# A change to a kernel

A Trainium2 kernel in Tile. Each change is traced through the code before it is run; then its result is given, and at the end why.

## The inputs

From the reference program:

~~~python
kernel_name = 'mk_hybrid_d1_jaxref_r4_895a68'
~~~

The reference program's inputs, by name, type and shape:

~~~text
L0_attn_a_x: float32 [2, 2048, 256]
L0_attn_a_wq: float32 [256, 256]
L0_attn_a_wk: float32 [256, 256]
L0_attn_a_wv: float32 [256, 256]
L0_attn_a_wo: float32 [256, 256]
L0_attn_b_Wqk: float32 [256, 512]
L0_attn_b_bqk: float32 [512]
L0_attn_b_Wgate: float32 [256, 16]
L0_attn_b_bgate: float32 [16]
L0_attn_b_Wproj: float32 [256, 256]
L0_attn_b_bproj: float32 [256]
L0_ffn_gate_w: float32 [8, 256]
L0_ffn_w1: float32 [8, 256, 256]
L0_ffn_w2: float32 [8, 256, 256]
~~~

## The kernel

This version passes the check below. Parts that the changes do not touch are left out, as marked.

~~~python
from contextlib import ExitStack
import concourse.bass as bass
import concourse.tile as tile
from concourse import mybir
from concourse._compat import with_exitstack
F32 = mybir.dt.float32
I32 = mybir.dt.int32
BF16 = mybir.dt.bfloat16
AF = mybir.ActivationFunctionType
ALU = mybir.AluOpType
AX = mybir.AxisListType
PSUM = bass.MemoryType.PSUM
DRAM = bass.MemoryType.DRAM
P = 128
B, S, D = 2, 2048, 256
N = B * S
NT = N // P
GT = 4
NG = NT // GT
GW = GT * P
BG = NG // B
NC = D // P
H, HD = 16, 16
HW = HD + 1
EPS_LN = 1e-5
EPS_ATTN = 1e-6
# ... lines 27 to 31 left out
PAD = 256
# ... lines 33 to 41 left out
TOK = D4 + D + H
ORDERED = {mybir.EngineType.PE, mybir.EngineType.Activation, mybir.EngineType.DVE, mybir.EngineType.Pool}
STEPS = [2.0 * 4.0**-i for i in range(13)] + [2.0**-24]
def _constants():
# ... lines 46 to 48 left out
    parts, first, two = {}, {}, {}
# ... lines 50 to 81 left out
    at, all_parts, cols = {}, [], 0
# ... lines 83 to 88 left out
        at[place] = (begin, cols - begin)
    return np.ascontiguousarray(np.concatenate(all_parts, 1)), at
@with_exitstack
def hybrid_kernel(ctx: ExitStack, tc: tile.TileContext, x, wq, wk, wv, wo, wqk, bqk, wgate, bgate, wproj, bproj,
                  gate_wt, w1t, w2t, consts, out, at):
    nc = tc.nc
    cpool = ctx.enter_context(tc.tile_pool(name="const", bufs=1))
# ... lines 96 to 102 left out
    def part(t, name):
        o, n = at[name]
        return t[:, o : o + n]
# ... lines 106 to 109 left out
    cst = constants(cpool, "parts", F32, nc.scalar)
    two = constants(cpool, "two", BF16, nc.gpsimd)
    def con(name):
        return part(cst, name)
    ident = con("ident")
# ... lines 115 to 117 left out
    xg = []
# ... lines 119 to 141 left out
        for to, n in ((0, C4), (C4, P - C4)):
# ... lines 143 to 147 left out
    nc.sync.dma_start(out=bt_sb[:, 0 : D4 + D], in_=bqk[C4 : 2 * D].partition_broadcast(P))
    nc.sync.dma_start(out=bt_sb[:, D4 + D : TOK], in_=bgate.partition_broadcast(P))
    bproj_sb = cpool.tile([P, D], F32, name="bproj_sb")
    nc.sync.dma_start(out=bproj_sb, in_=bproj.partition_broadcast(P))
    class Norm:
        def __init__(self, pool, xin):
            self.xin = xin
            self.stats = pool.tile([P, GT, 6], F32, name="ln_stats", tag="ln_stats")
            self.mv = pool.tile([P, GT, 2], F32, name="ln_mv", tag="ln_mv")
            self.rstd = pool.tile([P, GT], F32, name="ln_rstd", tag="ln_rstd")
        def measure(self, i):
            nc.vector.bn_stats(self.stats[:, i, :], self.xin[:, i, :])
            nc.vector.bn_aggr(self.mv[:, i, :], self.stats[:, i, :])
        def scale(self):
            nc.vector.tensor_scalar_add(self.rstd, self.mv[:, :, 1], EPS_LN)
            nc.gpsimd.tensor_tensor(self.rstd, self.rstd, con("neg_half"), ALU.pow)
        def apply(self, xn, i):
            nc.vector.tensor_scalar(xn[:, i, 0:D], self.xin[:, i, :], self.mv[:, i, 0:1], self.rstd[:, i : i + 1],
                                    ALU.subtract, ALU.mult)
    def layernorm(pool, xin, xn):
        norm = Norm(pool, xin)
        for i in range(GT):
            norm.measure(i)
        norm.scale()
        for i in range(GT):
            norm.apply(xn, i)
    def transposed(pool, psum, xn, copies=None):
        xnT = pool.tile([P, NC, GW], F32, name="xnT", tag="xnT")
        for c in range(NC):
            pt = psum.tile([P, GW], F32, name="xnT_ps", tag="mm")
            for i in range(GT):
                nc.tensor.transpose(pt[:, i * P : (i + 1) * P], xn[:, i, c * P : (c + 1) * P], ident)
            if c and copies is None:
                nc.vector.tensor_copy(xnT[:, c, :], pt)
# ... lines 182 to 200 stand in the diff
            fst = constants(one, "first", F32, nc.scalar)
            wk_sb, wq_sb, wv_sb, wo_sb = (weight(w, f"{n}_sb", D, nc.scalar, one)
                                          for w, n in ((wk, "wk"), (wq, "wq"), (wv, "wv"), (wo, "wo")))
            pool = st.enter_context(tc.tile_pool(name="la", bufs=2))
            spool = st.enter_context(tc.tile_pool(name="la_st", bufs=2))
            mm = st.enter_context(tc.tile_pool(name="la_mm", bufs=2, space=PSUM))
            sc = st.enter_context(tc.tile_pool(name="la_sc", bufs=1, space=PSUM))
            po = st.enter_context(tc.tile_pool(name="la_o", bufs=1, space=PSUM))
            pkv = st.enter_context(tc.tile_pool(name="la_kv", bufs=1, space=PSUM))
            nil = zeros[:, 0:1].to_broadcast([P, GW])
            vms = []
            for n in range(3):
# ... lines 213 to 362 stand in the diff
        for k in range(N, NROW, P):
            nc.sync.dma_start(out=rows[k : k + P, :], in_=zeros)
            nc.sync.dma_start(out=acc[k : k + P, :], in_=zeros[:, 0:D])
        acc_t = acc[0:N, :].rearrange("(g n p) d -> g p n d", p=P, n=GT)
        rows_t = rows[0:N, :].rearrange("(g n p) d -> g p n d", p=P, n=GT)
        pool = st.enter_context(tc.tile_pool(name=f"mr_{name}", bufs=1))
        score = pool.tile([P, 2, NT // 2, E], F32, name="score")
        class Route:
            def __init__(self, g, psum):
                self.g, self.psum = g, psum
                self.norm = Norm(pool, xg[g])
            def store(self):
                nc.sync.dma_start(out=acc_t[self.g], in_=xg[self.g])
            def normalize(self):
                self.xr = pool.tile([P, GT, XR], F32, name="xr", tag="xr")
                for i in range(GT):
                    self.norm.apply(self.xr, i)
            def transposes(self, copies=None):
                self.xnT = transposed(pool, self.psum, self.xr, copies)
            def logits(self):
                lt_ps = self.psum.tile([P, P], F32, name="lt_ps", tag="mm")
                for c in range(NC):
                    for i in range(GT):
                        nc.tensor.matmul(lt_ps[32 * i : 32 * i + 32, :], gate_sb[:, c, :],
                                         self.xnT[:, c, i * P : (i + 1) * P], start=(c == 0), stop=(c == NC - 1))
                self.lt = pool.tile([P, P], F32, name="lt", tag="lt")
                nc.scalar.copy(self.lt, lt_ps)
            def probabilities(self):
                l_ps = self.psum.tile([P, GT, 32], F32, name="l_ps", tag="mm")
                nc.tensor.transpose(l_ps.rearrange("p i r -> p (i r)"), self.lt, ident)
                l_ps = l_ps[:, :, 0:E]
                mx = pool.tile([P, GT], F32, name="r_max", tag="r_max")
                nc.vector.reduce_max(mx, l_ps, axis=AX.X)
                ex = pool.tile([P, GT, E], F32, name="r_exp", tag="r_exp")
                nc.vector.tensor_tensor(ex, l_ps, mx.unsqueeze(2).to_broadcast([P, GT, E]), ALU.subtract)
                nc.scalar.activation(ex, ex, AF.Exp)
                self.ex = ex
            def normalized(self):
                ex = self.ex
                sums = pool.tile([P, GT], F32, name="r_sum", tag="r_sum")
                nc.vector.reduce_sum(sums, ex, axis=AX.X)
                nc.vector.reciprocal(sums, sums)
                self.pr = pool.tile([P, GT, E], F32, name="probs", tag="probs")
                nc.vector.tensor_tensor(self.pr, ex, sums.unsqueeze(2).to_broadcast([P, GT, E]), ALU.mult)
                nc.gpsimd.tensor_copy(self.xr[:, :, D:XR], self.pr)
                nc.sync.dma_start(out=rows_t[self.g], in_=self.xr)
            def pairs(self):
                mine = self.pr.unsqueeze(3).to_broadcast([P, GT, E, E])
                theirs = self.pr.unsqueeze(2).to_broadcast([P, GT, E, E])
                bef = pool.tile([P, GT, 2, E, E], F32, name="bef", tag="bef")
                tie = pool.tile([P, GT, E, E], F32, name="tie", tag="tie")
                nc.vector.tensor_tensor(bef[:, :, 0], theirs, mine, ALU.is_gt)
                nc.vector.tensor_tensor(tie, theirs, mine, ALU.is_equal)
                nc.gpsimd.tensor_tensor(tie.rearrange("p i a b -> p i (a b)"), tie.rearrange("p i a b -> p i (a b)"),
                                        con("earlier").unsqueeze(1).to_broadcast([P, GT, E * E]), ALU.mult)
                nc.gpsimd.tensor_tensor(bef[:, :, 0], bef[:, :, 0], tie, ALU.add)
                nc.gpsimd.tensor_tensor(bef[:, :, 1], bef[:, :, 0], theirs, ALU.mult)
                self.bef = bef
            def ranks(self):
                both = pool.tile([P, GT, 2, E], F32, name="both", tag="both")
                nc.vector.reduce_sum(both, self.bef, axis=AX.X)
                rank, front = both[:, :, 0, :], both[:, :, 1, :]
                nc.vector.tensor_scalar(front, front, THRESHOLD, -16.0, ALU.is_ge, ALU.mult)
                nc.vector.scalar_tensor_tensor(rank, rank, 1.0, self.pr, ALU.add, ALU.subtract)
                g = self.g
# ... lines 428 to 450 stand in the diff
        with ExitStack() as st:
            pool = st.enter_context(tc.tile_pool(name=f"mx_{name}", bufs=2))
            one = st.enter_context(tc.tile_pool(name=f"mo_{name}", bufs=1))
            mm = st.enter_context(tc.tile_pool(name=f"mm_{name}", bufs=4, space=PSUM))
            yp = st.enter_context(tc.tile_pool(name=f"my_{name}", bufs=2, space=PSUM))
            sm = st.enter_context(tc.tile_pool(name=f"ms_{name}", bufs=2, space=PSUM))
            r_ps = sm.tile([P, 2, P], F32, name="r_ps", tag="sm")
            for h in range(2):
                nc.tensor.transpose(r_ps[:, h, :], score[:, h].rearrange("p t e -> p (t e)"), ident)
            R = one.tile([P, 2 * P], F32, name="R")
            nc.vector.tensor_copy(R, r_ps.rearrange("p h t -> p (h t)"))
            thr = one.tile([P, 1], F32, name="thr")
            nc.vector.memset(thr, -8.0)
            hit = one.tile([P, 2 * P], BF16, name="hit")
            steps = con("thirds").rearrange("p (i k) -> p i k", k=3)
            def total(cols, lhs, n=1):
                t_ps = sm.tile([P, n], F32, name="t_ps", tag="sm")
                nc.tensor.matmul(t_ps, lhs, cols, start=True, stop=True)
                return t_ps
            for i, d in enumerate(STEPS):
                cand = pool.tile([P, 3], F32, name="cand", tag="cand")
                nc.vector.tensor_scalar(cand, steps[:, i, :], thr, None, ALU.add)
                n_in = pool.tile([P, 3], BF16, name="n_in", tag="n_in")
                for k in range(3):
                    nc.vector.tensor_scalar(hit, R, cand[:, k : k + 1], None, ALU.is_ge, ALU.add,
# ... lines 476 to 479 left out
                nc.vector.tensor_scalar(got, cnt, float(CAP), None, ALU.is_ge, ALU.add, accum_out=up)
                nc.vector.scalar_tensor_tensor(thr, up, d, thr, ALU.mult, ALU.add)
            n_gt = one.tile([P, 1], BF16, name="n_gt")
            keep = one.tile([P, 2 * P], F32, name="keep")
            nc.vector.tensor_scalar(keep, R, thr, None, ALU.is_gt, ALU.add, accum_out=n_gt)
            eq = one.tile([P, 2 * P], F32, name="eq")
            nc.vector.tensor_scalar(eq, R, thr, None, ALU.is_equal)
            nil = zeros[:, 0:1].to_broadcast([P, 2 * P])
            run = one.tile([P, 2 * P], F32, name="run")
            last = one.tile([P, 2], BF16, name="last")
# ... lines 490 to 505 left out
            s_ps = sm.tile([P, 2, P], F32, name="s_ps", tag="sm")
            for h in range(2):
                nc.tensor.transpose(s_ps[:, h, :], run[:, h * P : (h + 1) * P], ident)
            slot = one.tile([P, 2 * P], I32, name="slot")
# ... lines 510 to 517 left out
            w_ps = [mm.tile([P, 2, 4, 16], F32, name=f"w_ps{q}", tag="mm") for q in range(2)]
# ... lines 519 to 564 left out
            for e in range(E):
# ... lines 566 to 577 left out
                for b in range(GT):
                    y_ps = yp.tile([P, D], F32, name="y_ps", tag="y")
# ... lines 580 to 584 left out
                    add = nc.gpsimd.indirect_dma_start(
# ... lines 586 to 589 left out
                    for other in added:
                        tc.add_manual_dep(add.ins, other.ins.name, landed, reason="sums of the expert before")
# ... lines 592 to 594 left out
    def windowed_attention(src, added, route):
        src_t = src[0:N, :].rearrange("(g n p) d -> g p n d", p=P, n=GT)
        with ExitStack() as st:
            one = st.enter_context(tc.tile_pool(name="wa_one", bufs=1))
            pool = st.enter_context(tc.tile_pool(name="wa", bufs=2))
            kpool = st.enter_context(tc.tile_pool(name="wa_k", bufs=2))
            mm = st.enter_context(tc.tile_pool(name="wa_mm", bufs=2, space=PSUM))
            sc = st.enter_context(tc.tile_pool(name="wa_sc", bufs=1, space=PSUM))
            pp = st.enter_context(tc.tile_pool(name="wa_pt", bufs=2, space=PSUM))
            vms = []
            for n in range(3):
                vm = one.tile([P, GT, 2, H4 // 2, 2, HD], F32, name=f"wvm{n}")
# ... lines 607 to 615 left out
            class Group:
                def __init__(self, g):
                    self.g, self.first = g, g % BG == 0
                    self.past = groups.get(g - 1)
                def begin(self):
                    self.norm = Norm(pool, xg[self.g])
                def normalize(self):
                    self.xn = pool.tile([P, GT, D], F32, name="wa_xn", tag="xn", bufs=1)
                    for i in range(GT):
                        self.norm.apply(self.xn, i)
                    nc.gpsimd.tensor_tensor(xg[self.g], xg[self.g], bproj_sb.unsqueeze(1).to_broadcast([P, GT, D]),
                                            ALU.add)
                def transposes(self):
                    self.xnT = transposed(pool, mm, self.xn, "ACT")
                    self.tk = kpool.tile([P, GT, TOK], F32, name="tk", tag="tk")
                    self.own = self.tk[:, :, D4 + C4 : D4 + D]
# ... lines 632 to 677 left out
                def gates_begin(self):
                    self.gl = gl = pool.tile([P, GT, H], F32, name="gl", tag="gl")
                    gm = pool.tile([P, GT], F32, name="gm", tag="gm")
                    logits = self.tk[:, :, D4 + D : TOK]
# ... lines 682 to 732 left out
            class Tile:
                def __init__(self, g, i):
                    self.g, self.i, self.t = g, i, (g % BG) * GT + i
                def scores(self):
                    i, t = self.i, self.t
                    kT, qm = groups[self.g].kT, groups[self.g].qm
                    tok = slice(i * P, (i + 1) * P)
# ... lines 740 to 747 left out
                    for n in range(2):
                        nc.tensor.matmul(sn[:, n].rearrange("p h c -> p (h c)"), ident_bf,
                                         mask_sb[:, on + n * 256 : on + n * 256 + 256], start=True, stop=False,
                                         skip_group_check=True)
                    nc.tensor.matmul(sb, ident_bf, mask_sb[:, ob : ob + 256], start=True, stop=False,
                                     skip_group_check=True)
# ... lines 754 to 766 left out
                    nc.tensor.matmul(sb, qm[96:P, 1, tok], kT[96:P, k0 - P : k0 + P], start=False, stop=True,
                                     skip_group_check=True)
                def maxima(self):
# ... lines 770 to 775 left out
                    self.den = pool.tile([P, H4], F32, name="wden", tag="wden")
# ... lines 777 to 784 left out
                def transpose(self, k):
                    o, w = ((0, 3), (3, 4), (7, 2))[k]
                    skip = max(0, 2 - self.t) if k == 0 else max(0, 1 - self.t) if k == 1 else 0
                    ps = pp.tile([P, w, P], F32, name="pt_ps", tag="pt")
                    for n in range(skip, w):
                        nc.tensor.transpose(ps[:, n, :], self.pr[:, (o + n) * P : (o + n + 1) * P], ident)
                    pt = pool.tile([P, w, P], F32, name="pt", tag=f"pt{k}")
                    nc.scalar.copy(pt[:, skip:w, :], ps[:, skip:w, :])
                    if k == 0:
                        self.pts = []
                    self.pts.append(pt)
# ... lines 796 to 803 left out
                def others(self):
                    og = groups[self.g].og
                    self.o_ps = pp.tile([P, 3, P], F32, name="wo_ps", tag="pt")
                    nc.tensor.transpose(self.o_ps[:, 1, :], og[:, self.i, 0:P], ident)
                    nc.tensor.transpose(self.o_ps[:, 2, :], self.cb, ident)
                    self.cT = pool.tile([P, 2, P], F32, name="cT", tag="cT")
                    nc.scalar.copy(self.cT, self.o_ps[:, 1:3, :])
                def values(self):
                    g, i, t, o_ps, pts = self.g, self.i, self.t, self.o_ps, self.pts
                    vb = groups[g].vb
                    def va(back):
                        n = g * GT + i - back
                        return vms[n // GT % 3][:, n % GT]
                    nc.tensor.transpose(o_ps[0:R4, 0, :], groups[g].og[:, i, P:D4], ident)
                    def weigh(pair, par, v, p, q, start):
                        nc.tensor.matmul(o_ps[R4 + 32 * pair : R4 + 32 * pair + 32, 0, q],
                                         v[:, par, pair].rearrange("p s e -> p (s e)"), p, start=start, stop=True,
                                         skip_group_check=True)
                    everyone = slice(0, P)
                    far = [(0, 2 - n, pts[0][:, n, :]) for n in range(3) if t >= 2 - n]
                    far += [(1, 1 - n, pts[1][:, n, :]) for n in range(2) if t >= 1 - n]
                    near = [(par, half) for par in range(2) for half in range(2)]
                    for k in range(5):
                        if k < len(far):
                            par, back, p = far[k]
                            weigh(0, par, va(back), p, everyone, k == 0)
                        if k < 4:
                            par, half = near[k]
                            q = slice(64 * half, 64 * half + 64)
                            for pair, pt in ((1, pts[1][:, 2 + par, q]), (2, pts[2][:, par, q])):
                                weigh(pair, par, va(0) if half else vb[:, i], pt, q, k == 0)
                    nc.vector.tensor_tensor(self.cT[:, 1, :], o_ps[:, 0, :], self.cT[:, 1, :], ALU.mult)
                def project(self):
                    y_ps = mm.tile([P, D], F32, name="pj_ps", tag="mm")
                    for c in range(NC):
                        nc.tensor.matmul(y_ps, self.cT[:, c, :], wproj_sb[:, c, :], start=(c == 0), stop=(c == NC - 1))
# ... lines 840 to 852 stand in the diff
                    last.transpose(0)
                    last.transpose(1)
                    last.coefficients()
                    call(groups, last.g, "sum_values", last.i)
                if i == 0:
                    call(groups, g, "softmax_begin")
                if now:
                    now.scores()
                if last:
                    last.transpose(2)
                if now:
                    now.maxima()
                    now.exponentials((2, 3))
                if i == 0:
                    call(groups, coming, "keys_before")
                    call(groups, g, "softmax_end")
                    if coming + 1 < NG:
                        groups[behind] = Group(behind)
                elif i == 1:
                    call(routes, past, "normalize")
                    call(routes, past - 1, "pairs")
                elif i == 2:
                    call(groups, coming, "gates_begin")
                    measure(groups, behind, 2, 3)
                    if behind in groups:
                        groups[behind].norm.scale()
                    call(routes, past - 1, "ranks")
                else:
                    call(groups, behind, "normalize")
                    call(groups, coming, "sum_scores", 0)
                    call(groups, coming, "sum_scores", 1)
                for n in ((0, 1), (2,), (3,), ())[i]:
                    call(groups, g, "weigh_values", n)
# ... lines 886 to 924 left out
            for g in range(NG):
                load = nc.sync.dma_start(out=xg[g], in_=src_t[g])
                for add in added:
                    tc.add_manual_dep(load.ins, add.ins.name, landed, reason="sums of the last expert")
            with tc.manual_schedule(engines=ORDERED):
# ... lines 930 to 949 left out
                last = None
                for g in range(NG):
                    for i in range(GT):
                        now = Tile(g, i)
                        slot(g, i, now, last)
                        last = now
# ... lines 956 to 961 left out
    with ExitStack() as st:
        route, rows, score = router(st, mid, "a")
        linear_attention(route)
        added = experts(mid, "a", rows, score)
    with ExitStack() as st:
        route, rows, score = router(st, out, "b")
        windowed_attention(mid, added, route)
        experts(out, "b", rows, score)
def kernel(**inputs):
# ... lines 971 to 976 left out
    consts, at = _constants()
# ... lines 978 to 985 left out
    arrays, args = {}, []
    for name, v in given.items():
        v = np.ascontiguousarray(v)
        arrays[f"in_{name}"] = v
        args.append(nc.dram_tensor(f"in_{name}", v.shape, mybir.dt.from_np(v.dtype), kind="ExternalInput").ap())
# ... lines 991 to 995 left out
~~~

## The check

Each version is built for the chip and then run in the instruction-level simulator with its race detector on. The run must end, and the outputs must be finite and agree with the reference within bounds. A version can fail by a data race, a semaphore race, a deadlock, NaN or inf, wrong values, a read of memory that it has not written, or a refusal by the build. The simulator fills memory that was never written with NaN and refuses most reads of bytes that still belong to an earlier tile. Tile gives a tile its slot at its first write; tiles of one tag take their slots in the order in which the code first writes them, while other ready work may be reordered; a deadlock over slots is found when the kernel is built.

## Change 1, to the kernel above

~~~diff
--- before.py
+++ after.py
@@ -182,19 +182,13 @@
             else:
                 nc.scalar.copy(xnT[:, c, :], pt)
         return xnT
-    class Queue:
-        def __init__(self):
-            self.items = []
-        def step(self):
-            while self.items:
-                try:
-                    next(self.items[0])
-                    return
-                except StopIteration:
-                    self.items.pop(0)
-        def flush(self):
-            while self.items:
-                self.step()
+    def call(of, g, name, *args):
+        if g in of:
+            getattr(of[g], name)(*args)
+    def measure(of, g, *tiles):
+        if g in of:
+            for i in tiles:
+                of[g].norm.measure(i)
     def linear_attention(route):
         with ExitStack() as st:
             one = st.enter_context(tc.tile_pool(name="la_one", bufs=1))
@@ -213,150 +207,237 @@
                 vm = one.tile([P, 544], F32, name=f"vm{n}")
                 nc.gpsimd.memset(vm, 0.0)
                 vms.append(vm)
-            def feature(dst, ps):
-                r = pool.tile([P, GW], F32, name="f_relu", tag="f_relu")
-                e = pool.tile([P, GW], F32, name="f_exp", tag="f_exp")
-                nc.scalar.activation(r, ps, AF.Relu)
-                nc.scalar.activation(e, ps, AF.Exp)
-                nc.vector.scalar_tensor_tensor(dst, e, 1.0, r, ALU.min, ALU.add)
-            def project(xnT, w, hf):
-                ps = mm.tile([P, GW], F32, name="qk_ps", tag="mm")
-                for c in range(NC):
-                    nc.tensor.matmul(ps, w[:, c, hf * P : (hf + 1) * P], xnT[:, c, :],
-                                     start=(c == 0), stop=(c == NC - 1))
-                return ps
-            zs = {}
-            def prepare(g):
-                xn = pool.tile([P, GT, D], F32, name="la_xn", tag="xn", bufs=1)
-                layernorm(pool, xg[g], xn)
-                xnT = transposed(pool, mm, xn)
-                yield
-                kT = pool.tile([P, 2, GW], F32, name="kT", tag="kT")
-                z = pool.tile([P, 2, GW], F32, name="z", tag="z", bufs=1)
-                zl = pool.tile([P, 2], F32, name="z_last", tag="z_last")
-                zs[g] = zl
-                for hf in range(2):
-                    feature(kT[:, hf, :], project(xnT, wk_sb, hf))
-                    init = 0.0 if g % BG == 0 else zs[g - 1][:, hf : hf + 1]
-                    nc.vector.tensor_tensor_scan(z[:, hf, :], kT[:, hf, :], nil, init, ALU.add, ALU.add)
-                nc.gpsimd.tensor_copy(zl, z[:, :, GW - 1])
-                yield
-                qT = pool.tile([P, 2, GW], F32, name="qT", tag="qT", bufs=1)
-                for hf in range(2):
-                    feature(qT[:, hf, :], project(xnT, wq_sb, hf))
-                    nc.gpsimd.tensor_tensor(z[:, hf, :], qT[:, hf, :], z[:, hf, :], ALU.mult)
-                yield
-                d_ps = mm.tile([P, P], F32, name="den_ps", tag="mm")
-                hr = part(fst, "head_rows").rearrange("p (h r) -> p h r", h=2)
-                for hf in range(2):
+            groups, routes = {}, {}
+            class Group:
+                def __init__(self, g):
+                    self.g = g
+                    self.norm = Norm(pool, xg[g])
+                def normalize(self):
+                    self.xn = pool.tile([P, GT, D], F32, name="la_xn", tag="xn", bufs=1)
                     for i in range(GT):
-                        nc.tensor.matmul(d_ps[32 * i : 32 * i + 32, :], hr[:, hf, :], z[:, hf, i * P : (i + 1) * P],
-                                         start=(hf == 0), stop=(hf == 1))
-                den = pool.tile([P, P], F32, name="den", tag="den")
-                nc.vector.tensor_scalar_add(den, d_ps, EPS_ATTN)
-                nc.vector.reciprocal(den, den)
-                yield
-                rh = part(fst, "row_heads").rearrange("p (i h c) -> p i h c", i=GT, h=2)
-                qd = pool.tile([P, 2, GW], F32, name="qd", tag="qd")
-                for hf in range(2):
-                    r_ps = mm.tile([P, GW], F32, name="rden_ps", tag="mm")
+                        self.norm.apply(self.xn, i)
+                def transposes(self):
+                    self.xnT = transposed(pool, mm, self.xn)
+                def project(self, w, hf):
+                    ps = mm.tile([P, GW], F32, name="qk_ps", tag="mm")
+                    for c in range(NC):
+                        nc.tensor.matmul(ps, w[:, c, hf * P : (hf + 1) * P], self.xnT[:, c, :],
+                                         start=(c == 0), stop=(c == NC - 1))
+                    r = pool.tile([P, GW], F32, name="f_relu", tag="f_relu")
+                    e = pool.tile([P, GW], F32, name="f_exp", tag="f_exp")
+                    nc.scalar.activation(r, ps, AF.Relu)
+                    nc.scalar.activation(e, ps, AF.Exp)
+                    return r, e
+                def feature(self, dst):
+                    r, e = self.begun
+                    nc.vector.scalar_tensor_tensor(dst, e, 1.0, r, ALU.min, ALU.add)
+                def keys(self, hf):
+                    if hf == 0:
+                        self.kT = pool.tile([P, 2, GW], F32, name="kT", tag="kT")
+                        self.z = pool.tile([P, 2, GW], F32, name="z", tag="z", bufs=1)
+                        self.zl = pool.tile([P, 2], F32, name="z_last", tag="z_last")
+                    self.begun = self.project(wk_sb, hf)
+                def key_sums(self, hf):
+                    self.feature(self.kT[:, hf, :])
+                    init = 0.0 if self.g % BG == 0 else groups[self.g - 1].zl[:, hf : hf + 1]
+                    nc.vector.tensor_tensor_scan(self.z[:, hf, :], self.kT[:, hf, :], nil, init, ALU.add, ALU.add)
+                    if hf == 1:
+                        nc.gpsimd.tensor_copy(self.zl, self.z[:, :, GW - 1])
+                def queries(self, hf):
+                    if hf == 0:
+                        self.qT = pool.tile([P, 2, GW], F32, name="qT", tag="qT", bufs=1)
+                    self.begun = self.project(wq_sb, hf)
+                def products(self, hf):
+                    self.feature(self.qT[:, hf, :])
+                    nc.gpsimd.tensor_tensor(self.z[:, hf, :], self.qT[:, hf, :], self.z[:, hf, :], ALU.mult)
+                def normalizers(self):
+                    d_ps = mm.tile([P, P], F32, name="den_ps", tag="mm")
+                    hr = part(fst, "head_rows").rearrange("p (h r) -> p h r", h=2)
+                    for hf in range(2):
+                        for i in range(GT):
+                            nc.tensor.matmul(d_ps[32 * i : 32 * i + 32, :], hr[:, hf, :],
+                                             self.z[:, hf, i * P : (i + 1) * P], start=(hf == 0), stop=(hf == 1))
+                    self.den = pool.tile([P, P], F32, name="den", tag="den")
+                    nc.vector.tensor_scalar_add(self.den, d_ps, EPS_ATTN)
+                    nc.vector.reciprocal(self.den, self.den)
+                def divide(self):
+                    rh = part(fst, "row_heads").rearrange("p (i h c) -> p i h c", i=GT, h=2)
+                    self.qd = qd = pool.tile([P, 2, GW], F32, name="qd", tag="qd")
+                    r_ps = [mm.tile([P, GW], F32, name="rden_ps", tag="mm") for _ in range(2)]
+                    for hf in range(2):
+                        for i in range(GT):
+                            nc.tensor.matmul(r_ps[hf][:, i * P : (i + 1) * P], rh[:, i, hf, :], self.den, start=True,
+                                             stop=True)
+                    for hf in range(2):
+                        nc.vector.tensor_tensor(qd[:, hf, :], r_ps[hf], self.qT[:, hf, :], ALU.mult)
+                    self.qm = qm = pool.tile([P, 2, 2, GW], F32, name="qm", tag="qm")
+                    for par in range(2):
+                        o = at["parity"][0] + par
+                        nc.scalar.activation(qm[:, par, :, :], qd, AF.Copy, scale=cst[:, o : o + 1])
+            carried = {"state": None, "sums": None}
+            class Tile:
+                def __init__(self, g, i):
+                    self.g, self.i = g, i
+                    self.tok = slice(i * P, (i + 1) * P)
+                def scores(self):
+                    own, tok = groups[self.g], self.tok
+                    s_ps = [sc.tile([P, 4, P], F32, name=f"s_ps{j}", tag=f"sc{j}") for j in range(4)]
+                    for hf in range(2):
+                        for j in range(4):
+                            rows = slice(32 * j, 32 * j + 32)
+                            nc.tensor.matmul(s_ps[j][:, 2 * hf : 2 * hf + 2, :], own.kT[rows, hf, tok],
+                                             own.qm[rows, :, hf, tok], start=True, stop=True)
+                    causal = part(fst, "causal").unsqueeze(1).to_broadcast([P, 4, P])
+                    self.at_sb = []
+                    for j in range(4):
+                        a = pool.tile([P, 4, P], F32, name="a_sb", tag=f"a{j}")
+                        if j == 3:
+                            raw = pool.tile([P, 4, P], F32, name="a_raw", tag="a_raw")
+                            nc.scalar.copy(raw, s_ps[j])
+                            nc.gpsimd.tensor_tensor(a, raw, causal, ALU.mult)
+                        else:
+                            nc.vector.tensor_tensor(a, s_ps[j], causal, ALU.mult)
+                        self.at_sb.append(a)
+                def values(self):
+                    own, tok = groups[self.g], self.tok
+                    v_ps = mm.tile([P, D], F32, name="v_ps", tag="mm")
+                    for c in range(NC):
+                        nc.tensor.matmul(v_ps, own.xnT[:, c, tok], wv_sb[:, c, :], start=(c == 0), stop=(c == NC - 1))
+                    self.vm = vm = vms[(self.g * GT + self.i) % 3]
+                    for par in range(2):
+                        to = vm[:, par * D : par * D + D].rearrange("p (q s e) -> p q s e", s=2, e=HD)
+                        nc.scalar.copy(to[:, :, par, :],
+                                       v_ps.rearrange("p (q s e) -> p q s e", s=2, e=HD)[:, :, par, :])
+                    k_ps = mm.tile([P, NC, P], F32, name="kt_ps", tag="mm")
+                    for hf in range(2):
+                        nc.tensor.transpose(k_ps[:, hf, :], own.kT[:, hf, tok], ident)
+                    self.kt = pool.tile([P, NC, P], F32, name="k_tok", tag="k_tok")
+                    nc.scalar.copy(self.kt, k_ps)
+                def outputs(self):
+                    g, i, vm = self.g, self.i, self.vm
+                    qd = groups[g].qd
+                    first = g % BG == 0 and i == 0
+                    last = g % BG == BG - 1 and i == GT - 1
+                    oT_ps = po.tile([P, 2, P], F32, name="oT_ps", tag="oT")
+                    if not first:
+                        for hf in range(2):
+                            nc.tensor.matmul(oT_ps[:, hf, :], carried["state"][:, hf, :], qd[:, hf, self.tok],
+                                             start=(hf == 0), stop=False, skip_group_check=True)
+                    for hf in range(2):
+                        for par in range(2):
+                            for j in range(4):
+                                o = par * D + (4 * hf + j) * 32
+                                nc.tensor.matmul(oT_ps[32 * j : 32 * j + 32, hf, :], vm[:, o : o + 32],
+                                                 self.at_sb[j][:, 2 * hf + par, :],
+                                                 start=(first and hf == 0 and par == 0), stop=(hf == 1 and par == 1),
+                                                 skip_group_check=True)
+                    self.oT = pool.tile([P, NC, P], F32, name="oT", tag="oT")
+                    nc.scalar.copy(self.oT, oT_ps)
+                    if not last:
+                        if first:
+                            carried["sums"] = pkv.tile([P, 2, P], F32, name="st_ps", tag="kv")
+                        st_ps = carried["sums"]
+                        pairs = vm.rearrange("p (a b) -> p a b", a=2)[:, :, 0:D].rearrange(
+                            "p a (q s e) -> p q a s e", s=2, e=HD)[:, :, :, 0, :]
+                        for hf in range(2):
+                            nc.tensor.matmul(st_ps[:, hf, :].rearrange("p (q a e) -> p q a e", a=2, e=HD),
+                                             self.kt[:, hf, :], pairs[:, 4 * hf : 4 * hf + 4, :, :],
+                                             start=(first and hf == 0), stop=True, skip_group_check=True)
+                        carried["state"] = state = spool.tile([P, 2, P], F32, name="state", tag="state")
+                        nc.vector.tensor_tensor(state, st_ps,
+                                                part(fst, "heads").unsqueeze(1).to_broadcast([P, 2, P]), ALU.mult)
+                def project(self):
+                    y_ps = mm.tile([P, D], F32, name="wo_ps", tag="mm")
+                    for c in range(NC):
+                        nc.tensor.matmul(y_ps, self.oT[:, c, :], wo_sb[:, c, :], start=(c == 0), stop=(c == NC - 1))
+                    x = xg[self.g][:, self.i, :]
+                    nc.vector.tensor_tensor(x, y_ps, x, ALU.add)
+            def slot(g, i, now, last):
+                coming, behind, past = g + 1, g + 2, g - 1
+                if now:
+                    now.scores()
+                if i == 1:
+                    call(groups, coming, "key_sums", 1)
+                elif i == 2:
+                    call(groups, coming, "products", 1)
+                elif i == 3:
+                    call(groups, coming, "divide")
+                if now:
+                    now.values()
+                if i == 0:
+                    call(routes, past - 1, "probabilities")
+                elif i == 1:
+                    call(routes, past, "normalize")
+                    call(routes, past - 1, "pairs")
+                elif i == 2:
+                    call(routes, past - 1, "ranks")
+                    measure(groups, behind, 2, 3)
+                    if behind in groups:
+                        groups[behind].norm.scale()
+                else:
+                    call(groups, behind, "normalize")
+                if last:
+                    last.outputs()
+                if i == 0:
+                    call(groups, coming, "keys", 0)
+                elif i == 1:
+                    call(groups, coming, "queries", 0)
+                elif i == 2:
+                    call(routes, past, "transposes")
+                else:
+                    call(routes, past, "logits")
+                if last:
+                    last.project()
+                    if last.i == 0:
+                        routes[last.g] = route(last.g, mm)
+                    measure(routes, last.g, last.i)
+                    if last.i == GT - 1:
+                        routes[last.g].store()
+                        routes[last.g].norm.scale()
+                if i == 0:
+                    call(routes, past - 1, "normalized")
+                    call(groups, coming, "key_sums", 0)
+                    call(groups, coming, "keys", 1)
+                    if coming + 1 < NG:
+                        groups[behind] = Group(behind)
+                elif i == 1:
+                    call(groups, coming, "products", 0)
+                    call(groups, coming, "queries", 1)
+                    measure(groups, behind, 0, 1)
+                elif i == 2:
+                    call(groups, coming, "normalizers")
+                else:
+                    call(groups, behind, "transposes")
+            with tc.manual_schedule(engines=ORDERED):
+                for g in range(2):
+                    groups[g] = own = Group(g)
+                    measure(groups, g, *range(GT))
+                    own.norm.scale()
+                    own.normalize()
+                    if g == 0:
+                        own.transposes()
+                        own.keys(0)
+                        own.key_sums(0)
+                        own.keys(1)
+                        own.key_sums(1)
+                        own.queries(0)
+                        own.products(0)
+                        own.queries(1)
+                        own.products(1)
+                groups[0].normalizers()
+                groups[1].transposes()
+                groups[0].divide()
+                last = None
+                for g in range(NG):
                     for i in range(GT):
-                        nc.tensor.matmul(r_ps[:, i * P : (i + 1) * P], rh[:, i, hf, :], den, start=True, stop=True)
-                    nc.vector.tensor_tensor(qd[:, hf, :], r_ps, qT[:, hf, :], ALU.mult)
-                qm = pool.tile([P, 2, 2, GW], F32, name="qm", tag="qm")
-                for par in range(2):
-                    o = at["parity"][0] + par
-                    nc.scalar.activation(qm[:, par, :, :], qd, AF.Copy, scale=cst[:, o : o + 1])
-                yield xnT, kT, qd, qm
-            def scores(n, i, xnT, kT, qd, qm):
-                tok = slice(i * P, (i + 1) * P)
-                s_ps = [sc.tile([P, 4, P], F32, name=f"s_ps{j}", tag=f"sc{j}") for j in range(4)]
-                for hf in range(2):
-                    for j in range(4):
-                        rows = slice(32 * j, 32 * j + 32)
-                        nc.tensor.matmul(s_ps[j][:, 2 * hf : 2 * hf + 2, :], kT[rows, hf, tok], qm[rows, :, hf, tok],
-                                         start=True, stop=True)
-                causal = part(fst, "causal").unsqueeze(1).to_broadcast([P, 4, P])
-                at_sb = []
-                for j in range(4):
-                    a = pool.tile([P, 4, P], F32, name="a_sb", tag=f"a{j}")
-                    if j == 3:
-                        raw = pool.tile([P, 4, P], F32, name="a_raw", tag="a_raw")
-                        nc.scalar.copy(raw, s_ps[j])
-                        nc.gpsimd.tensor_tensor(a, raw, causal, ALU.mult)
-                    else:
-                        nc.vector.tensor_tensor(a, s_ps[j], causal, ALU.mult)
-                    at_sb.append(a)
-                v_ps = mm.tile([P, D], F32, name="v_ps", tag="mm")
-                for c in range(NC):
-                    nc.tensor.matmul(v_ps, xnT[:, c, tok], wv_sb[:, c, :], start=(c == 0), stop=(c == NC - 1))
-                vm = vms[n % 3]
-                for par in range(2):
-                    to = vm[:, par * D : par * D + D].rearrange("p (q s e) -> p q s e", s=2, e=HD)
-                    nc.scalar.copy(to[:, :, par, :],
-                                   v_ps.rearrange("p (q s e) -> p q s e", s=2, e=HD)[:, :, par, :])
-                k_ps = mm.tile([P, NC, P], F32, name="kt_ps", tag="mm")
-                for hf in range(2):
-                    nc.tensor.transpose(k_ps[:, hf, :], kT[:, hf, tok], ident)
-                kt = pool.tile([P, NC, P], F32, name="k_tok", tag="k_tok")
-                nc.scalar.copy(kt, k_ps)
-                return at_sb, kt, vm
-            def outputs(g, i, qd, at_sb, kt, vm, state, st_ps):
-                first = g % BG == 0 and i == 0
-                last = g % BG == BG - 1 and i == GT - 1
-                tok = slice(i * P, (i + 1) * P)
-                oT_ps = po.tile([P, 2, P], F32, name="oT_ps", tag="oT")
-                if not first:
-                    for hf in range(2):
-                        nc.tensor.matmul(oT_ps[:, hf, :], state[:, hf, :], qd[:, hf, tok], start=(hf == 0), stop=False,
-                                         skip_group_check=True)
-                for hf in range(2):
-                    for par in range(2):
-                        for j in range(4):
-                            o = par * D + (4 * hf + j) * 32
-                            nc.tensor.matmul(oT_ps[32 * j : 32 * j + 32, hf, :], vm[:, o : o + 32],
-                                             at_sb[j][:, 2 * hf + par, :],
-                                             start=(first and hf == 0 and par == 0), stop=(hf == 1 and par == 1),
-                                             skip_group_check=True)
-                if not last:
-                    if first:
-                        st_ps = pkv.tile([P, 2, P], F32, name="st_ps", tag="kv")
-                    pairs = vm.rearrange("p (a b) -> p a b", a=2)[:, :, 0:D].rearrange(
-                        "p a (q s e) -> p q a s e", s=2, e=HD)[:, :, :, 0, :]
-                    for hf in range(2):
-                        nc.tensor.matmul(st_ps[:, hf, :].rearrange("p (q a e) -> p q a e", a=2, e=HD), kt[:, hf, :],
-                                         pairs[:, 4 * hf : 4 * hf + 4, :, :],
-                                         start=(first and hf == 0), stop=True, skip_group_check=True)
-                    state = spool.tile([P, 2, P], F32, name="state", tag="state")
-                    nc.vector.tensor_tensor(state, st_ps, part(fst, "heads").unsqueeze(1).to_broadcast([P, 2, P]), ALU.mult)
-                oT = pool.tile([P, NC, P], F32, name="oT", tag="oT")
-                nc.scalar.copy(oT, oT_ps)
-                y_ps = mm.tile([P, D], F32, name="wo_ps", tag="mm")
-                for c in range(NC):
-                    nc.tensor.matmul(y_ps, oT[:, c, :], wo_sb[:, c, :], start=(c == 0), stop=(c == NC - 1))
-                nc.vector.tensor_tensor(xg[g][:, i, :], y_ps, xg[g][:, i, :], ALU.add)
-                return state, st_ps
-            *_, ready = prepare(0)
-            state = st_ps = pending = None
-            routing = Queue()
-            for g in range(NG):
-                xnT, kT, qd, qm = ready
-                coming = prepare(g + 1) if g + 1 < NG else iter(())
-                for i in range(GT):
-                    now = (g, i, qd, *scores(g * GT + i, i, xnT, kT, qd, qm))
-                    ready = next(coming, ready)
-                    if pending is not None:
-                        state, st_ps = outputs(*pending, state, st_ps)
-                    if i == 0 and g:
-                        routing.items.append(route(g - 1, mm).steps())
-                    ready = next(coming, ready)
-                    routing.step()
-                    if i == GT - 1:
-                        routing.step()
-                    pending = now
-            outputs(*pending, state, st_ps)
-            routing.items.append(route(NG - 1, mm).steps())
-            routing.flush()
+                        now = Tile(g, i)
+                        slot(g, i, now, last)
+                        last = now
+                slot(NG, 0, None, last)
+                for i in range(1, GT):
+                    slot(NG, i, None, None)
+                for i in range(GT - 1):
+                    slot(NG + 1, i, None, None)
     landed = mybir.DependencyInfo(mybir.DependencyClass.Sync, mybir.DependencyReason.DATA)
     def router(st, acc, name):
         rows = dpool.tile([NROW, XR], F32, name=f"rows_{name}")
@@ -428,23 +509,6 @@
                 half = score[:, :, g * GT // 2 : (g + 1) * GT // 2, :].rearrange("p h t e -> p t h e")
                 nc.vector.tensor_tensor(half, front.rearrange("p (t h) e -> p t h e", h=2),
                                         rank.rearrange("p (t h) e -> p t h e", h=2), ALU.subtract)
-            def steps(self):
-                self.store()
-                for i in range(GT):
-                    self.norm.measure(i)
-                self.norm.scale()
-                self.normalize()
-                yield
-                self.transposes()
-                yield
-                self.logits()
-                yield
-                self.probabilities()
-                self.normalized()
-                self.pairs()
-                yield
-                self.ranks()
-                yield
         return Route, rows, score
     def experts(acc, name, rows, score):
         table = dpool.tile([E, CAP], I32, name=f"table_{name}")
@@ -840,13 +904,6 @@
                     x = xg[self.g][:, self.i, :]
                     nc.vector.tensor_tensor(x, y_ps, x, ALU.add)
             groups, routes = {}, {}
-            def call(of, g, name, *args):
-                if g in of:
-                    getattr(of[g], name)(*args)
-            def measure(of, g, *tiles):
-                if g in of:
-                    for i in tiles:
-                        of[g].norm.measure(i)
             def slot(g, i, now, last):
                 coming, behind, past = g + 1, g + 2, g - 1
                 if last:
~~~

### Trace

1. The hunks, in order.
- Hunk 1 removes `Queue` and moves `call` and `measure` to kernel scope.
- Hunk 2 turns `prepare`, `scores` and `outputs` into classes `Group` and `Tile`, issued by `slot` under `tc.manual_schedule(engines=ORDERED)`. It touches PSUM tags `mm` (2 slots), `sc0..3`, `oT`, `kv`; SBUF tags `xn`, `z`, `qT` (1 slot), `xnT`, `kT`, `qd`, `qm`, `f_relu`, `f_exp`, `ln_*` (2 slots); and the router's one-slot tags.
- Hunk 3 removes `Route.steps`.
- Hunk 4 removes the local `call` and `measure` of `windowed_attention`.

2. Names. `call` and `measure` now stand before both attention functions with unchanged bodies. Whether the omitted lines call `steps`, `Queue` or `layernorm` cannot be read. NT = 32, NG = 8, BG = 4.

3. Space. No pool is added. PSUM holds `mm` 2 banks, `sc` 4, `po` 1, `pkv` 1, which is 8. The two `r_ps` tiles of [P, 512] fp32 fill both `mm` slots, one bank each. Groups and routes use `ln_*` tags in different pools.

4. Stage order of group c = g+1. `Group(c)` is created in slot (c-2, 0) when `coming + 1 < NG`, so g ≤ 5 gives groups 2..7. Measures 0,1 come at (c-2, 1); measures 2,3 and `scale` at (c-2, 2); `normalize` and `transposes` at (c-2, 3). At (g,0): `keys` 0, `key_sums` 0, `keys` 1. At (g,1): `key_sums` 1, `queries` 0, `products` 0, `queries` 1. At (g,2): `products` 1, `normalizers`. At (g,3): `divide`. Is `self.begun` overwritten before use? Each `feature` runs between two `project` calls, so each pair is consumed once. `init` reads `groups[self.g - 1].zl`, written one group earlier at (g-1, 1). The prologue gives group 1 exactly its measures, `scale`, `normalize` and `transposes` before slot (0,0).

5. One-slot group tags, with engines in code order.
- `xn`: in the prologue group 0's `transposes` precedes group 1's `normalize`; later both calls share slot 3.
- `z` of c is first written in `key_sums` 0 at (g,0); `z` of g was last read by `normalizers` at (g-1, 2).
- `qT` of c is first written at (g,1); the previous one was last read in `divide` at (g-1, 3).
Every release lies earlier in the code than the write that needs it.

6. `xnT`, two slots. At the end of (g,3), `xnT` of g+2 is written while g+1 is live. Is the slot of g free? Its last reader is `own.xnT[:, c, tok]` in `now.values()` of the same slot (g,3), issued earlier. `keys` and `queries` of g ran in group g-1. The slot is free in time.

7. `qd` and `qm`, two slots. `divide` of g+1 at (g,3) needs the slot of `qd` g-1. Its last read is `outputs` of tile (g-1, 3), issued at (g,0). `qm` g-1 was last read by `scores` at (g-1, 3). `kT` of g+1 at (g,0) takes the slot of g-1, last read in `values` at (g-1, 3). All three close.

8. Tile tags. `a0..a3` and `k_tok` of tile n are written in slot n and read by `last.outputs()` in slot n+1, after tile n+1 has written its own. Two are live, two slots exist. Tile n+2 writes after `outputs` of n. `vms[... % 3]` is rewritten by tile n+3, long after that read. `oT` is read by `project` in the same slot.

9. The `mm` rotation. A deadlock needs a tile whose reader is issued after the second next allocation. Slot (g,0): `v_ps`, `kt_ps`, `l_ps`, `qk_ps`, `wo_ps`, `qk_ps`. Each has its readers inside the same method: `l_ps` is read by `reduce_max` and the subtract in `probabilities`, `qk_ps` by Relu and Exp in `project`. Slot (g,3): `divide` allocates both `r_ps`; the previous two (`wo_ps`, `den_ps`) have readers already issued. Both multiplies into `qd` precede `v_ps`. Slot (g,2): two `xnT_ps`, each copied at once. No cycle forms.

10. Accumulation bits. `st_ps` gets `start` only at `first and hf == 0`; it owns the `kv` bank, so no other `start` clears it. The Trainium skill, PSUM — Partial Sum Buffer, states that a first matmul clears bits over its own bank and quadrants, and that later groups in other columns overwrite where bits are clear; that covers `hf == 1`. For g = 4, i = 0, `first` allocates a new `st_ps` in the single slot; the old one was last read at tile (3,2), since (3,3) is `last`. `carried["state"]` is read at the top of `outputs` before being replaced. In `divide`, each `start=True, stop=True` writes its own 128 columns and nothing accumulates. Moving `nc.scalar.copy(self.oT, oT_ps)` upward still leaves it after all 16 matmuls.

11. Routes. `last.i == 0` occurs in slot (g,1), which creates route g and measures tile 0 after `project`. Tiles 1, 2 follow at (g,2), (g,3); tile 3, `store` and `scale` at (g+1, 0). Then `normalize` (g+1,1), `transposes` (g+1,2), `logits` (g+1,3), `probabilities` and `normalized` (g+2,0), `pairs` (g+2,1), `ranks` (g+2,2). For route 7: (8,0) stores, (8,1..3) run three stages, (9,0..2) finish; the tail loops cover exactly these. At g = 0, `past` = -1 is absent and `call` skips.

12. Router tags, one slot each. Does route g overwrite what route g-1 still needs?
- `ln_stats`, `ln_mv` of g are first written late in (g,1); route g-1's `normalize`, the last reader of `mv` and `rstd`, stands earlier in (g,1).
- `xr` of g at (g+1,1); `xr` of g-1 finished with `normalized` at (g+1,0), whose DMA `rows_t` depends only on earlier work.
- `probs` of g at (g+2,0); `probs` of g-1 is last read by `ranks` at (g+1,2).
- `lt` of g at (g+1,3); the previous one was read at (g+1,0). `bef` is written at i = 1 and read at i = 2.
Each release precedes the next write.

13. `xg`. `normalize` of group g+2 reads `xg[g+2]` at (g,3), before any `project` adds into it at (g+2,1). The route measures and stores after those adds. Values match the old order, and Tile sets the waits from these accesses. `Queue` carried no waits.

14. Weighing. Operands and engines are those of the removed code; Pool instructions touch SBUF only (`raw`, `z`, `qT`). No fault was found. The riskiest new accesses are the write of `xnT` g+2, closed by `now.values()` standing before `call(groups, behind, "transposes")`, and the route's `ln_mv`, closed by `call(routes, past, "normalize")` standing before `measure(routes, last.g, last.i)`. A slot deadlock is the residual risk. The forecast is a pass.

Verdict before the run: it passes the check (chance of passing: 85 in 100).

### Result

The version passed the check.

## Why change 1 passed

A near version failed with a data race:

~~~text
PsumBankConflict: PSUM bank conflict (core 0): PE WRITE(rden_ps_283) and the earlier PE WRITE(rden_ps_283) both use PSUM bank 0, partitions 0-31, and nothing orders them: the earlier instruction is PE instruction #33 and engine PE is only synchronized with PE instructions through #32. PSUM collision: two Tensor Engine matmuls from different row tiles (stationary operands at SBUF partitions 0 and 32, tiling mode 32x128) write the same PSUM bank quadrant (partitions 0-127 and 0-127) without ordering. The PE array runs different row tiles of one tiling mode concurrently; on trn2 this is NRT error 1004 (PSUM_COLLISION) at 4 or more fp32 columns per matmul and silently wrong sums at 1-2 columns.
[cut]
~~~

From that version to this one:

~~~diff
--- before.py
+++ after.py
@@ -265,10 +265,8 @@
                     self.qd = qd = pool.tile([P, 2, GW], F32, name="qd", tag="qd")
                     r_ps = [mm.tile([P, GW], F32, name="rden_ps", tag="mm") for _ in range(2)]
-                    for k in range(GT):
-                        for hf in range(2):
-                            i = (k + hf) % GT
-                            rows = slice(32 * i, 32 * i + 32)
-                            nc.tensor.matmul(r_ps[hf][:, i * P : (i + 1) * P], rh[rows, i, hf, :], self.den[rows, :],
-                                             start=True, stop=True)
+                    for hf in range(2):
+                        for i in range(GT):
+                            nc.tensor.matmul(r_ps[hf][:, i * P : (i + 1) * P], rh[:, i, hf, :], self.den, start=True,
+                                             stop=True)
                     for hf in range(2):
                         nc.vector.tensor_tensor(qd[:, hf, :], r_ps[hf], self.qT[:, hf, :], ALU.mult)
~~~

The riskiest place is `divide`, where four matmuls write four 128-column blocks of one PSUM bank, `r_ps[hf][:, i * P : (i + 1) * P]`, on all 128 partitions, with only queue order between them. The operands `rh[:, i, hf, :]` and `self.den` span all 128 partitions, so no matmul is a row tile.

The near version sliced them as `rh[rows, i, hf, :]` and `self.den[rows, :]` with `rows = slice(32 * i, 32 * i + 32)`. For `hf = 0`, k = 0 and 1 give i = 0 and 1, stationary operands at partitions 0 and 32: likely the pair the message reports on `rden_ps_283`, "tiling mode 32x128", bank 0.

The deciding rule is in the message and in the Trainium skill, PSUM — Partial Sum Buffer: different row tiles must not access one bank at the same time, and software must order them; different columns do not help. Rotating `i` across the two tiles left each bank written by all four row tiles.

The passing `scores` also uses row tiles; there each `j` owns its bank through `tag=f"sc{j}"`. The pass is a simulator result; the chip is not run.

The trace in hindsight. The forecast was right. Steps 5 to 7, 9 and 12 decided it: each slot release precedes the next first write, and the build found no deadlock, which settles the doubt of step 14. Step 10 undercounts the writers of `oT_ps`: there are 16 matmuls only when `first` holds, and 18 otherwise, with the two on `carried["state"]`; the copy into `self.oT` follows all of them. Step 10 cleared `divide` on accumulation bits and disjoint columns alone; it never asked whether the four writers of one bank are row tiles, the hazard the near version met, and no step checked this for `scores`. Step 2 left open whether omitted lines call `steps` or `Queue`; the build shows no executed line does. Step 3 omitted the SBUF total; it fit.

To carry over. When a change regroups matmuls that write one PSUM tile, check the partition range of `lhsT` and `rhs` for each writer: 32-row slices at different start partitions that write the same bank quadrant in one tiling mode need a bank each, or a wait or an explicit drain between them, while full 128-partition operands may share a bank in separate columns.
